# A change to a kernel

A Trainium2 kernel in raw Bass. Each change is traced through the code before it is run; then its result is given, and at the end why.

## The inputs

From the reference program:

~~~python
kernel_name = 'mk_prb_d2_jaxref_r8_4e878e'
~~~

The reference program's inputs, by name, type and shape:

~~~text
L0_attn_x: float32 [16, 512, 128]
L0_attn_W_DQ: float32 [64, 8]
L0_attn_W_UQ: float32 [8, 64]
L0_attn_W_DKV: float32 [128, 8]
L0_attn_W_UKV: float32 [16, 128]
L0_attn_W_QR: float32 [64, 8]
L0_attn_W_KR: float32 [64, 8]
L0_attn_W_O: float32 [8, 8]
L0_attn_q_norm_w: float32 [8]
L0_attn_k_norm_w: float32 [8]
L0_ffn_W_r: float32 [128, 128]
L0_ffn_W_k: float32 [128, 128]
L0_ffn_W_v: float32 [128, 128]
L0_ffn_mu_r: float32 [128]
L0_ffn_mu_k: float32 [128]
L1_attn_w_qkv: float32 [128, 384]
L1_attn_w_proj: float32 [128, 128]
L1_attn_b_proj: float32 [128]
L1_ffn_fc1_A: float32 [32, 128, 64]
L1_ffn_fc1_B: float32 [32, 64, 512]
L1_ffn_fc2_A: float32 [32, 512, 64]
L1_ffn_fc2_B: float32 [32, 64, 128]
L1_ffn_fc1_logits: float32 [32]
L1_ffn_fc2_logits: float32 [32]
~~~

## The kernel

This version passes the check below. Parts that the changes do not touch are left out, as marked.

~~~python
import collections
import math
from contextlib import ExitStack
from itertools import zip_longest
import numpy as np
import concourse.bass as bass
from concourse import mybir
F32 = mybir.dt.float32
BF16 = mybir.dt.bfloat16
I32 = mybir.dt.int32
U16 = mybir.dt.uint16
ALU = mybir.AluOpType
ACT = mybir.ActivationFunctionType
AX_X = mybir.AxisListType.X
P = 128
NB, T, D = 16, 512, 128
H, HD = 16, 8
NT = T // P
G = 4
NG = H // G
FF = 512
NF = FF // P
PRIM, RANK = 32, 64
NC = PRIM * RANK // P
VW = 32
SCALE = float(HD) ** -0.5
LN_EPS = 1e-5
RMS_EPS = 1.1920929e-07
NEG = -1e30
TWO_ONES = 1.0 + 0x3F80 / 2.0 ** 23
PHI = (1.0 + math.sqrt(5.0)) / 2.0
GELU_C, GELU_K = 0.7978845608028654, 0.044715
Q_PARTS = (0, 0, 1, 0, 1, 2)
K_PARTS = (0, 1, 0, 2, 1, 0)
TERMS = len(Q_PARTS)
BROW = 48
BIAS_ROWS = 4 * 3
MROW = BROW + BIAS_ROWS
KROWS = MROW + 2
E, HALF = 2, P // 2
STACK_DMAS = 2 * E * TERMS
MROW_DMAS = 2
FIRST, LAST = -2, NB
COMPOSE_FROM = 24
ST_BANKS, MAX_BANKS = 2, 4
PACKS = {
    0: (((0, 0),), ((2, 0), (2, 2)), ((0, 1),), ((1, 0), (3, 0)), ((0, 2),), ((1, 1), (3, 1)), ((0, 3),),
        ((2, 1), (2, 3)), ((1, 2), (3, 2)), ((1, 3), (3, 3))),
    1: tuple(((kt, j),) for kt in range(NT) for j in (1, 0, 3, 2)),
}
TILES = [[(p, pack, tile) for p, pack in enumerate(PACKS[layer]) for tile in pack] for layer in range(2)]
PACK_ROWS = len(PACKS[0])
EXPS = [len(PACKS[layer]) for layer in range(2)]
def beside_tiles(layer):
    seen, order = collections.Counter(), []
    for _, _, (kt, j) in TILES[layer]:
        e, qt = 1 - j % E, NT - 1 - kt
        order.append((e + E * seen[e, qt], qt))
        seen[e, qt] += 1
    return order
BESIDE = [beside_tiles(layer) for layer in range(2)]
def max_blocks(i):
    _, pack, tile = TILES[0][i]
    qt = BESIDE[0][i][1]
    if qt == 1:
        column, diagonal = 2 * P * pack.index(tile), (P, 3 * P)
    elif qt == NT - 1:
        column, diagonal = 0, (3 * P,)
    else:
        column, diagonal = (0 if qt == 2 else 3 * P), (2 * P, 3 * P)
    return column, (diagonal if tile == pack[-1] else None)
def max_column(j, qt):
    return 2 * NT * (j % E) + NT * (j // E) + qt
def place(layer, kt, j):
    if layer == 1:
        return G * kt + j, 0, T
    width = T - P * kt
    row, column = {0: (j, 0), 1: (G + j, 0), 3: (G + j, T - P), 2: (2 * G + j % 2, 2 * P * (j // 2))}[kt]
    return row, column, width
WORK_USES = {
    0: {"OT0": (1, 0, -1), "MT0": (4, 0, 0), "FR": (6, 1, 1), "FK": (8, 0, 1), "FV": (13, 0, 1),
        "OT1": (16, 0, -1), "XT": (19, 0, 2), "MT1": (20, 0, 0), "PJ0": (22, 0, 2), "PJ1": (24, 1, 2),
        "PJ2": (28, 0, 2), "PJ3": (31, 0, 2), "OT2": (34, 0, 0), "MT2": (37, 2, 0), "FT": (40, 0, 1),
        "QT": (46, 0, 2), "OT3": (49, 0, 0), "KT": (51, 0, 2), "MT3": (57, 1, 1)},
# ... lines 85 to 89 left out
OTHER_WORK = {
    0: {"MIX": (0, 1), "LN": (4, 2), "NORM": (7, 2), "VALUES": (15, 1), "POST": (21, -1), "STORE": (22, -1),
        "SQUARE": (32, 2), "MEAN": (34, 2), "ROOT": (38, 2), "SCALE_QK": (43, 2)},
    1: {"LN": (4, 2), "NORM": (16, 2), "BESIDE": (22, -1), "STORE": (32, -1)},
}
USES = [sorted(((n, use[2]) for n, use in WORK_USES[layer].items()), key=lambda n: WORK_USES[layer][n[0]][0])
        for layer in range(2)]
def bf16_parts(x):
    parts, left = [], np.asarray(x, np.float64)
    for _ in range(3):
        bits = left.astype(np.float32).view(np.uint32)
        bits = ((bits + 0x7FFF + ((bits >> 16) & 1)) >> 16).astype(np.uint32)
        parts.append(bits.astype(np.uint16))
        left = left - (bits << 16).view(np.float32).astype(np.float64)
    return parts
def position_tables():
# ... lines 106 to 111 left out
    def sign_bits(x):
        return np.where(x > 0, 0x3F80, np.where(x < 0, 0xBF80, 0)).astype(np.uint16)
# ... lines 114 to 116 left out
    for n, (query, key) in enumerate(((g * g, -f1 * p), (g, -f2 * p)), start=2):
        q_rows[3 * n:3 * n + 3], k_rows[3 * n:3 * n + 3] = sign_bits(query), bf16_parts(key)
    near = np.exp(-np.abs(pos[:, None] - pos[None, :])) + np.float32(1e-8)
    near = near.astype(np.float64) / np.exp((f1 + f2 * g)[None, :] * (p[:, None] - p[None, :]) * SCALE)
    near = np.stack([near[P * b:P * b + P, P * b:P * b + P].T for b in range(NT)], axis=1)
    return order, q_rows, k_rows, near.astype(np.float32)
class Body:
    def __init__(self, layer, number, i=None):
        self.layer, self.number, self.i = layer, number, i
        self.beside = None
    def has(self, off):
        return 0 <= self.number + off < NB
    def parity(self, off):
        return (self.number + off) % 2
    def due(self, name, slot):
        at = {**WORK_USES[self.layer], **OTHER_WORK[self.layer]}[name]
        return at[0] == slot and self.has(at[-1])
    def out(self, name, slot, more=0):
        at, later, off = WORK_USES[self.layer][name]
        return at + later + more == slot and self.has(off)
    def after(self, name, slot, later):
        at, off = OTHER_WORK[self.layer][name]
        return at + later == slot and self.has(off)
    def count(self, per, extra=0, off=0):
        fixed = per * (self.number + off) + extra
        return fixed if self.i is None else self.i * (2 * per) + fixed
    def packs(self, layer, u, number, off=0):
        return EXPS[layer] * (NG * (self.number + off) + u) + number
    def use(self, name):
        table = USES[self.layer]
        before = sum(1 for n in range(FIRST, self.number) for _, off in table if 0 <= n + off < NB)
        for n, off in table:
            if n == name:
                break
            before += self.has(off)
        return before if self.i is None else self.i * (2 * len(table)) + before
    def other_layers_uses(self, name):
        other = self.beside
        slot = WORK_USES[self.layer][name][0] + (other.layer == 0)
        table = USES[other.layer]
        before = sum(1 for n in range(FIRST, other.number) for _, off in table if 0 <= n + off < NB)
        return before + sum(1 for n, off in table if WORK_USES[other.layer][n][0] < slot and other.has(off))
def run(body):
    for _ in body:
        pass
def run_first_layer(eng, body):
    for n in range(FIRST + 2, LAST - 1):
        run(body(Body(0, n)))
def run_both_layers(body, n):
    old, new = Body(0, LAST - 1 + n), Body(1, FIRST + n)
    old.beside, new.beside = new, old
    for _ in zip_longest(body(old), body(new)):
        pass
def run_second_layer(eng, body):
    for n in range(FIRST + 2, LAST + 1):
        run(body(Body(1, n)))
def wait(eng, sem, value):
    if not isinstance(value, int) or value > 0:
        eng.wait_ge(sem, value)
def wait_apart(eng, sem, value, passed):
    if not isinstance(value, int):
        eng.wait_ge(sem, value)
        eng.sem_inc(passed, 1)
    elif value > 0:
        eng.wait_ge(sem, value)
def build(nc, a, out):
    x_in = a["L0_attn_x"]
    x1_dram = nc.dram_tensor("x1_between_layers", (NB, T, D), F32).ap()
    parts_dram = nc.dram_tensor("parts_scratch", (2, 3, P, T), BF16).ap()
# ... lines 186 to 193 left out
    with ExitStack() as ctx:
        def sb(name, shape, dt=F32):
            return ctx.enter_context(nc.sbuf_tensor(name, shape, dt))
        def sem(name):
            return ctx.enter_context(nc.semaphore(name))
        s1 = ctx.enter_context(nc.psum_tensor("scores_for_max", [P, MAX_BANKS, T], F32))
        st = ctx.enter_context(nc.psum_tensor("scores_transposed", [P, ST_BANKS, T], F32))
        acc = ctx.enter_context(nc.psum_tensor("pv_acc", [P, T], F32))
        work = ctx.enter_context(nc.psum_tensor("work", [P, T], F32))
        stacks = sb("stacks", [P, 2, 2, H // E * T], BF16)
        qs = [stacks[:, p, 0, :].rearrange("p (h n) -> p h n", h=H // E) for p in range(2)]
        ks = [stacks[:, p, 1, :].rearrange("p (h n) -> p h n", h=H // E) for p in range(2)]
        stage_a2 = sb("stage_a2", [P, NC * FF])
        probs = sb("probs", [P, 2 * PACK_ROWS, T])
# ... lines 208 to 210 left out
        xnT = sb("xnT", [P, 2, T + 1])
        x_tile = sb("x_tile", [P, NT, D])
        xn = sb("xn", [P, NT, D])
        x_res = sb("x_res", [P, NT, D])
        x_new = sb("x_new", [P, NT, D])
# ... lines 216 to 224 left out
        stats = sb("stats", [P, NT, 6])
        mv = sb("mv", [P, NT, 2])
        rstd = sb("rstd", [P, NT])
        sqr = sb("sqr", [P, NT, 2 * P])
        ssq = sb("ssq", [P, NT * 32])
        rrms = sb("rrms", [P, NT * 32])
        maxs = sb("maxs", [P, 2, G * NT])
        msp = sb("msp", [P, 2, G * NT], BF16)
        mT = sb("mT", [2 * G * NT, P], BF16)
        rsum = sb("rsum", [P, NT, G])
# ... lines 235 to 266 left out
        setup_pe = sem("setup_pe")
        setup_pool = sem("setup_pool")
        rep_chain = sem("rep_chain")
        passed = sem("passed")
        ready = sem("ready")
        S = []
        for layer in range(2):
            S.append({n: sem(f"{n}_{layer}") for n in (
# ... lines 275 to 278 left out
                "vals_done",
                "red_done", "msplit", "ln", "xn_done", "mix_done", "rms", "rest_done",
                "beside_done", "rec", "gelu", "hidden_done",
                "part2_done", "post",
                "pow_ln", "kact_done", "masked", "emul_pool", "k_done", "slots_moved")})
        block = ctx.enter_context(nc.Block())
        ENGINES = 5
        SETUP_LOADS, LATER_LOADS = 18, 10
        def border(eng, n):
            eng.drain().then_inc(ready, 1)
            eng.wait_ge(ready, ENGINES * n)
# ... lines 290 to 293 left out
        def load_for_compose(eng, n):
            stage, name = compose_loads[n]
            eng.dma_start(stage.rearrange("p (c n) -> p c n", c=NC),
                          a[name].rearrange("(c p) n -> p c n", p=P)).then_inc(compose_in[n], 16)
        @block.sync
        def _(sp):
# ... lines 300 to 321 left out
            def body(B):
                s, layer = S[B.layer], B.layer
                def load_stack(side):
                    wait_apart(sp, s["parts_stored"], B.count(32, 32, 1), passed)
                    wait_apart(sp, s["st_ready"], B.count(NG * EXPS[layer], 0), passed)
                    dst = (qs, ks)[side][B.parity(1)]
                    for t, part in enumerate((Q_PARTS, K_PARTS)[side]):
                        heads = parts_dram[side, part].rearrange("(h e d) n -> e d h n", e=E, d=HD)
                        for e in range(E):
                            row = HALF * e + HD * t
                            sp.dma_start(dst[row:row + HD, :, :], heads[e]).then_inc(s["stack_loaded"], 16)
                def load_x(off):
                    wait_apart(sp, s["xn_done"], B.count(NT, 0, off), passed)
                    sp.dma_start(x_tile[:], x_src[layer][B.count(1, off)].rearrange("(t p) f -> p t f", p=P)
                                 ).then_inc(s["x_loaded"], 16)
                for u in range(NG):
                    if u == 0 and B.number == FIRST:
                        load_x(2)
                    off = (u + 1) // NG
                    nu = (u + 1) % NG
                    if B.has(off):
                        wait_apart(sp, s["work_taken"], B.use(f"MT{u}") + 1, passed)
                        for part in range(2):
                            sp.dma_start(
                                qs[B.parity(off)][MROW + part::HALF, G // E * nu:G // E * nu + G // E, :]
                                .rearrange("e j (x n) -> e (j x) n", n=P),
                                mT[2 * NT * E * part:2 * NT * E * (part + 1), :]).then_inc(s["mrow_loaded"], 16)
                    if u == 0 and B.has(-1):
                        if layer == 0:
                            wait(sp, s["post"], B.count(2, 0, -1))
                        elif B.has(-2):
                            sp.wait_ge(s["work_taken"], Body(1, B.number - 1).use("PR") + 1)
                        sp.dma_start(x_res[:], x_src[layer][B.count(1, -1)].rearrange("(t p) f -> p t f", p=P)
                                     ).then_inc(s["res_loaded"], 16)
                    if u < 2 and B.has(1) and (layer == 1 or u == 0):
                        load_stack(u)
                        if layer == 0:
                            load_stack(1)
                    if u == 2 and B.has(3):
                        load_x(3)
                    if u == 3 and B.has(2):
                        wait_apart(sp, s["stack_loaded"], B.count(16 * STACK_DMAS, 0, 2), passed)
                        for side in range(2):
                            wait_apart(sp, s["part2_done"], B.count(2, side + 1, 2), passed)
                            sp.dma_start(parts_dram[side].rearrange("a f n -> f a n"), parts[:, side]
                                         ).then_inc(s["parts_stored"], 16)
                    yield
# ... lines 369 to 377 left out
            run(first)
            sp.wait_ge(setup_pool, 5)
            run(body(Body(0, FIRST + 1)))
            run_first_layer(sp, body)
            old = S[0]
            sp.wait_ge(old["xn_done"], NT * NB)
            sp.wait_ge(old["x_stored"], 16 * NT * (LAST - 2))
            sp.wait_ge(old["stack_loaded"], 16 * STACK_DMAS * NB)
# ... lines 386 to 401 left out
        def _(pe):
# ... lines 403 to 414 left out
            def compose_first(slot):
                c = (slot - COMPOSE_FROM) // 2
                if slot < COMPOSE_FROM or slot % 2 or c >= NC:
                    return
                if c == 0:
                    pe.wait_ge(setup_dve, 6)
                    pe.wait_ge(compose_in[1], 16)
                last = mm(st[:, 0, :], stage_a1[:, P * c:P * c + P], stage_b1[:, FF * c:FF * c + FF],
                          start=(c == 0), stop=(c == NC - 1))
                if c == NC - 1:
                    last.then_inc(setup_pe, 1)
            def compose_second(slot):
                f, c = slot // NC, slot % NC
                if slot == 0:
                    pe.wait_ge(setup_dve, 7)
                    pe.wait_ge(compose_in[2], 16)
                last = mm(st[:, 1, P * f:P * f + P], stage_a2[:, FF * c + P * f:FF * c + P * f + P],
                          stage_b2[:, P * c:P * c + P], start=(c == 0), stop=(c == NC - 1))
                if slot == NF * NC - 1:
                    last.then_inc(setup_pe, 1)
            def body(B):
                s, layer = S[B.layer], B.layer
                def claim(name):
                    wait(pe, s["work_taken"], B.use(name))
                    if B.beside:
                        wait(pe, S[B.beside.layer]["work_taken"], B.other_layers_uses(name))
                def taken_out(name):
                    pe.wait_ge(s["work_taken"], B.use(name) + 1)
# ... lines 443 to 459 left out
                def scores_t(u, i):
# ... lines 461 to 463 left out
                    if (kt, j) == pack[0]:
                        wait(pe, s["exp_done"], B.packs(layer, u, number) - ST_BANKS + 1)
                    q0 = P * kt if layer == 0 else 0
                    column = place(layer, kt, j)[1]
# ... lines 468 to 471 left out
                    if (kt, j) == pack[-1]:
                        last.then_inc(s["st_ready"], 1)
                def scores_max(off, su, i):
                    if su == 0 and i == 0:
                        pe.wait_ge(s["stack_loaded"], B.count(16 * STACK_DMAS, 16 * STACK_DMAS, off))
# ... lines 477 to 480 left out
                    if tile == pack[0]:
                        wait(pe, s["red_done"], before - MAX_BANKS + 1)
                    j, qt = BESIDE[layer][i]
                    bank, column = s1[:, before % MAX_BANKS, :], 0
# ... lines 485 to 507 left out
                def other(slot):
# ... lines 509 to 517 left out
                    if B.due(f"MT{u}", slot):
                        claim(f"MT{u}")
                        pe.wait_ge(s["msplit"], B.count(2 * NG, 2 * mu_ + 2, mo))
                        tr(work[0:2 * G * NT, 0:P // 2].bitcast(BF16), msp[:].rearrange("p a b -> p (a b)"),
                           identb[:]).then_inc(full, 1)
                    if B.due("XT", slot):
                        claim("XT")
                        pe.wait_ge(s["xn_done"], B.count(NT, NT, 2))
                        for t in range(NT):
                            last = tr(work[:, P * t:P * t + P], xn[:, t, :], ident[:])
# ... lines 528 to 561 left out
                    else:
                        for f in range(NF):
                            if B.due(f"H{f}", slot):
                                claim(f"H{f}")
                                mm(work[:], w1[:, P * f:P * f + P], xnT[:, B.parity(1), 1:T + 1],
                                   start=True, stop=True).then_inc(full, 1)
                        if B.due("AT", slot):
                            claim("AT")
                            taken_out("OT1")
                            for t in range(NT):
                                last = tr(work[:, P * t:P * t + P], att[:, t, :], ident[:])
                            last.then_inc(full, 1)
                        if B.due("PR", slot):
                            claim("PR")
                            taken_out("AT")
# ... lines 577 to 579 left out
                            last.then_inc(full, 1)
                        if B.due("VP", slot):
                            claim("VP")
                            for t in range(NT):
# ... lines 584 to 597 left out
                        for side, name in enumerate(("QT", "KT")):
                            if B.due(name, slot):
                                claim(name)
                                if side == 0:
# ... lines 602 to 604 left out
                for u in range(NG):
                    for kt in range(NT):
                        pvo, pu = (-1, NG - 1) if u == 0 else (0, u - 1)
                        if B.has(pvo):
                            pv(pvo, pu, kt)
                        so, su = (0, u + 2) if u < 2 else (1, u - 2)
                        for j in range(NT):
                            if B.has(0):
                                scores_t(u, 4 * kt + j)
                            if B.has(so):
                                scores_max(so, su, 4 * kt + j)
                            other(16 * u + 4 * kt + j)
                            yield
# ... lines 618 to 625 left out
            run_both_layers(body, 0)
            pe.wait_ge(S[0]["red_done"], NG * EXPS[0] * NB)
            run_both_layers(body, 1)
            border(pe, 1)
# ... lines 630 to 632 left out
        def _(act):
# ... lines 634 to 640 left out
            def body(B):
                s, layer = S[B.layer], B.layer
                full, taken = s["work_full"], s["work_taken"]
                def filled(name):
                    act.wait_ge(full, B.use(name) + 1)
                def other(slot):
                    u = slot // 16
                    mo, mu_ = (u + 1) // NG, (u + 1) % NG
                    if B.out(f"MT{u}", slot):
                        filled(f"MT{u}")
                        wait(act, s["mrow_loaded"], B.count(NG * 16 * MROW_DMAS, 16 * MROW_DMAS * mu_, mo))
                        fn(mT[:], work[0:2 * G * NT, 0:P // 2].bitcast(BF16), ACT.Copy).then_inc(taken, 1)
                    if B.out("XT", slot):
# ... lines 654 to 660 left out
                    if layer == 0:
# ... lines 662 to 667 left out
                        for t in range(NT):
                            if B.out(f"PJ{t}", slot):
# ... lines 670 to 672 left out
                                fn(big[:, t, :], work[:], ACT.Copy).then_inc(taken, 1)
                        if B.due("VALUES", slot):
                            wait(act, s["pv_done"], B.count(NG * NT, 0))
                            fn(vals[:, B.parity(1), :, :, 0:HD],
                               big[:, :, 3 * P:4 * P].rearrange("p t (h d) -> p t h d", h=H), ACT.Copy
                               ).then_inc(s["vals_done"], 1)
                        if B.out("FT", slot):
                            filled("FT")
                            if B.has(-1):
                                act.wait_ge(s["post"], B.count(2, 2, -1))
                            fn(ffn[:, B.parity(1)].rearrange("p t d -> p (t d)"), work[:], ACT.Copy, scale=0.5
                               ).then_inc(taken, 1)
                        if B.due("SQUARE", slot):
                            act.wait_ge(taken, B.use("PJ3") + 1)
                            fn(sqr[:], big[:, :, 0:2 * P], ACT.Square).then_inc(s["sq_done"], 1)
                        if B.due("ROOT", slot):
                            act.wait_ge(s["rms"], B.count(4, 3, 2))
                            fn(rrms[:], ssq[:], ACT.Sqrt).then_inc(s["root_done"], 1)
                    else:
# ... lines 692 to 708 left out
                        if B.out("Y", slot):
                            filled("Y")
                            if B.has(-1):
                                act.wait_ge(s["beside_done"], B.count(2, 2, -1))
                            fn(ffn[:, B.parity(1)].rearrange("p t d -> p (t d)"), work[:], ACT.Copy
                               ).then_inc(taken, 1)
                def first_part(side):
                    filled(("QT", "KT")[side])
                    wait(act, s["parts_stored"], B.count(32, 0, 2))
                    fn(parts[:, side, 0, :], work[:], ACT.Copy).then_inc(s["part0_done"], 1)
                def second_part(side):
                    act.wait_ge(taken, B.use(("QT", "KT")[side]) + 1)
                    fn(parts[:, side, 1, :], rest[:, side], ACT.Copy).then_inc(s["part1_done"], 1)
                for u in range(NG):
                    for kt in range(NT):
                        for j in range(G):
                            number, pack, tile = TILES[layer][4 * kt + j]
                            if B.has(0) and tile == pack[-1]:
                                if layer == 0 and number == 0:
                                    wait(act, s["pv_done"], B.count(NG * NT, NT * (u - 1)))
                                if layer == 1 and j == 0:
                                    wait(act, s["pv_done"], B.count(NG * NT, NT * (u - 1) + kt + 1))
                                act.wait_ge(s["st_ready"], B.count(NG * EXPS[layer], EXPS[layer] * u + number + 1))
                                row = place(layer, *tile)[0] + (PACK_ROWS * (u % 2) if layer == 0 else 0)
                                fn(probs[:, row, :], st[:, B.packs(layer, u, number) % ST_BANKS, :], ACT.Exp, scale=SCALE
                                   ).then_inc(s["exp_done"], 1)
                            eo, eu = (-1, NG - 1) if u == 0 else (0, u - 1)
                            if j == 1 and kt == NT - 1 and B.has(eo):
                                act.wait_ge(s["pv_done"], B.count(NG * NT, NT * eu + NT, eo))
                                if B.has(-1 if u < 2 else 0):
                                    filled(f"OT{u}")
                                fn(accS[:], acc[:], ACT.Copy).then_inc(s["acc_taken"], 1)
                            other(16 * u + 4 * kt + j)
                            yield
            run(body(Body(0, FIRST)))
            act.wait_ge(setup_pool, 5)
            run(body(Body(0, FIRST + 1)))
            act.wait_ge(stage_free, 3)
# ... lines 747 to 755 left out
        def _(dve):
            v = nc.vector
            def weigh(l):
                dve.wait_ge(compose_in[3 * l], 16)
                rows = (stage_a1, stage_b2)[l].rearrange("p (c n) -> p c n", c=NC)
                v.tensor_tensor(rows, rows, lcol[:, l, :].unsqueeze(2).broadcast_to([P, NC, P]),
                                ALU.mult).then_inc(setup_dve, 1)
            def set_up():
                dve.wait_ge(setup_in, 16 * SETUP_LOADS)
# ... lines 765 to 773 left out
                for l in range(2):
                    last = v.reduce_max(lst[:, l, 0:1], lall[:, l, :], AX_X)
                last.then_inc(rep_chain, 1)
                dve.wait_ge(rep_chain, 1)
                for l in range(2):
                    last = v.tensor_scalar(lst[:, l, 1:2], lst[:, l, 0:1], -1.0, None, ALU.mult)
                last.then_inc(setup_dve, 1)
                dve.wait_ge(setup_act, 2)
# ... lines 782 to 785 left out
                for l in range(2):
                    for two, rows in enumerate((slice(0, 64), slice(64, P))):
                        own = lall[rows, l, :].rearrange("p (c two) -> p two c", two=2)[:, two, :]
                        last = v.tensor_scalar(lcol[rows, l, :], own, lst[rows, l, 3:4], None, ALU.mult)
                last.then_inc(rep_chain, 1)
                dve.wait_ge(rep_chain, 3)
                dve.wait_ge(setup_pe, 2)
                v.tensor_tensor(wcat[:], s1[:, 0, :].rearrange("p (a n) -> p a n", a=4),
                                blocks[:].unsqueeze(1).broadcast_to([P, 4, P]), ALU.mult)
                v.tensor_tensor(normw[:, 1, :], normw[:, 0, :], normw[:, 1, :], ALU.mult).then_inc(rep_chain, 1)
                dve.wait_ge(rep_chain, 4)
                other_map = wcat[:, 2, :].rearrange("p (h d) -> p h d", h=H)
                v.tensor_tensor(other_map, other_map, normw[:, 0, :].unsqueeze(1).broadcast_to([P, H, HD]), ALU.mult)
                v.memset(xnT[:, :, 0:1], 0.0).then_inc(setup_dve, 1)
                weigh(0)
            def before_second_body():
                weigh(1)
                dve.wait_ge(later_in, 16 * LATER_LOADS)
                v.tensor_scalar(mu[:, 2:4], mu[:, 0:2], -1.0, 1.0, ALU.mult, ALU.add).then_inc(rep_chain, 1)
                dve.wait_ge(rep_chain, 5)
            def after_second_body():
                dve.wait_ge(setup_pe, 3)
                v.tensor_copy(w1[:], st[:, 0, :]).then_inc(stage_free, 1)
                dve.wait_ge(setup_pe, 4)
                v.tensor_scalar(w2[:].rearrange("p f d -> p (f d)"), st[:, 1, :], 0.5, None, ALU.mult
                                ).then_inc(stage_free, 1)
                v.memset(vals[:, 1], 0.0).then_inc(rep_chain, 1)
                dve.wait_ge(rep_chain, 6)
                v.memset(vals[:, 1, :, :, HD:HD + 1].rearrange("p t h d -> p (t h) d"), 1.0
                         ).then_inc(stage_free, 1)
            def body(B):
                s, layer = S[B.layer], B.layer
                full, taken = s["work_full"], s["work_taken"]
                def filled(name):
                    dve.wait_ge(full, B.use(name) + 1)
                def taken_out(name):
                    dve.wait_ge(taken, B.use(name) + 1)
                def link(op, name, per, n, off):
                    op.then_inc(s[name], 1)
                    dve.wait_ge(s[name], B.count(per, n, off))
                def first(u, kt):
                    mo, mu_ = (u + 1) // NG, (u + 1) % NG
                    if kt == 0 and B.has(mo):
                        m = maxs[:, mu_ % 2, :]
                        dve.wait_ge(s["red_done"], B.packs(layer, mu_ + 1, 0, mo))
                        link(v.tensor_scalar(msp[:, 0, :], m, -1.0, None, ALU.mult),
                             "msplit", 2 * NG, 2 * mu_ + 1, mo)
                        v.scalar_tensor_tensor(out=msp[:, 1, :], in0=m, scalar=-1.0, in1=msp[:, 0, :],
                                               op0=ALU.mult, op1=ALU.subtract).then_inc(s["msplit"], 1)
                def other(slot):
                    u = slot // 16
                    oo, ou = (-1, u + 2) if u < 2 else (0, u - 2)
                    if B.out(f"OT{u}", slot):
                        filled(f"OT{u}")
                        heads = work[:].rearrange("p (t j c) -> p t j c", t=NT, j=G)
                        link(v.reciprocal(rsum[:], heads[:, :, :, HD]), "rec", NG, ou + 1, oo)
                        if ou == 0 and layer == 0 and B.has(oo - 1):
                            dve.wait_ge(s["post"], B.count(2, 2, oo - 1))
                        v.tensor_tensor(
                            att[:, :, G * HD * ou:G * HD * (ou + 1)].rearrange("p t (j d) -> p t j d", j=G),
                            heads[:, :, :, 0:HD], rsum[:].unsqueeze(3).broadcast_to([P, NT, G, HD]),
                            ALU.mult).then_inc(taken, 1)
                    if B.due("LN", slot):
                        dve.wait_ge(s["x_loaded"], B.count(16, 16, 2))
                        for t in range(NT):
                            last = v.bn_stats(stats[:, t, :], x_tile[:, t, :])
                        last.then_inc(s["ln"], 1)
                        wait_apart(dve, s["ln"], B.count(3, 1, 2), passed)
                        for t in range(NT):
                            last = v.bn_aggr(mv[:, t, :], stats[:, t, :])
                        link(last, "ln", 3, 2, 2)
                        v.tensor_scalar(mv[:, :, 1], mv[:, :, 1], LN_EPS, None, ALU.add).then_inc(s["ln"], 1)
                    if B.due("NORM", slot):
                        dve.wait_ge(s["pow_ln"], B.count(1, 1, 2))
                        for t in range(NT):
                            v.tensor_scalar(xn[:, t, :], x_tile[:, t, :], mv[:, t, 0:1], rstd[:, t:t + 1],
                                            ALU.subtract, ALU.mult).then_inc(s["xn_done"], 1)
                    for side, name in enumerate(("QT", "KT")):
                        if B.out(name, slot, 1):
                            leave_rest(side)
                    if layer == 0:
                        if B.due("MIX", slot):
                            xt = xnT[:, B.parity(1), :]
                            for n, mix in enumerate((fa, fb)):
                                link(v.tensor_scalar(mix[:], xt[:, 1:T + 1], mu[:, n:n + 1], None, ALU.mult),
                                     "mix_done", 4, 2 * n + 1, 1)
                                v.scalar_tensor_tensor(out=mix[:], in0=xt[:, 0:T], scalar=mu[:, 2 + n:3 + n],
                                                       in1=mix[:], op0=ALU.mult, op1=ALU.add
                                                       ).then_inc(s["mix_done"], 1)
                        if B.out("FV", slot):
                            filled("FV")
                            v.scalar_tensor_tensor(out=fa[:], in0=fc[:], scalar=1.0, in1=work[:],
                                                   op0=ALU.add, op1=ALU.mult).then_inc(taken, 1)
                        if B.due("MEAN", slot):
                            dve.wait_ge(s["sq_done"], B.count(1, 1, 2))
                            link(v.reduce_sum(ssq[:].rearrange("p (t x) -> p t x", t=NT),
                                              sqr[:].rearrange("p t (x d) -> p t x d", d=HD), AX_X),
                                 "rms", 4, 1, 2)
                            link(v.tensor_scalar(ssq[:], ssq[:], 1.0 / HD, RMS_EPS, ALU.mult, ALU.add),
                                 "rms", 4, 2, 2)
                            v.reciprocal(ssq[:], ssq[:]).then_inc(s["rms"], 1)
                        if B.due("SCALE_QK", slot):
                            dve.wait_ge(s["root_done"], B.count(1, 1, 2))
                            qk = big[:, :, 0:2 * P].rearrange("p t (x d) -> p t x d", d=HD)
                            v.tensor_tensor(qk, qk, rrms[:].rearrange("p (t x) -> p t x", t=NT)
                                            .unsqueeze(3).broadcast_to([P, NT, 2 * H, HD]), ALU.mult
                                            ).then_inc(s["rms"], 1)
                    else:
                        for f in range(NF):
                            if B.out(f"H{f}", slot, 1):
                                gelu_inner(f)
                            if B.out(f"H{f}", slot, 3):
                                gelu_outer(f)
                        if B.out("PR", slot):
                            filled("PR")
                            dve.wait_ge(s["beside_done"], B.count(2, 2, -1))
                            wait(dve, s["x_stored"], B.count(16 * NT, 0, -1))
                            v.tensor_tensor(x_new[:].rearrange("p t d -> p (t d)"), work[:],
                                            x_res[:].rearrange("p t d -> p (t d)"), ALU.add).then_inc(taken, 1)
                def leave_rest(side):
                    filled(("QT", "KT")[side])
                    dve.wait_ge(s["part0_done"], B.count(2, side + 1, 2))
                    v.tensor_tensor(rest[:, side], work[:], parts[:, side, 0, :], ALU.subtract).then_inc(taken, 1)
                def gelu_inner(f):
                    taken_out(f"H{f}")
                    v.scalar_tensor_tensor(out=fb[:], in0=fa[:], scalar=1.0, in1=fd[:], op0=ALU.add,
                                           op1=ALU.mult).then_inc(s["gelu"], 1)
                def gelu_outer(f):
                    dve.wait_ge(s["tanh_done"], B.count(NF, f + 1, 1))
                    v.scalar_tensor_tensor(out=big[:, f, :], in0=fc[:], scalar=1.0, in1=fd[:],
                                           op0=ALU.add, op1=ALU.mult).then_inc(s["hidden_done"], 1)
                for u in range(NG):
                    for kt in range(NT):
                        first(u, kt)
                        so, su = (0, u + 2) if u < 2 else (1, u - 2)
                        for j in range(NT):
                            m = NT * kt + j
                            number, pack, tile = TILES[layer][m]
                            if B.has(so) and layer == 0 and tile == pack[-1]:
                                dve.wait_ge(s["s1_ready"], B.packs(0, su, number + 1, so))
                                bank = s1[:, B.packs(0, su, number, so) % MAX_BANKS, :]
                                jh, qt = BESIDE[0][m]
                                column = max_column(jh, qt)
                                if qt == 1:
                                    v.reduce_max(maxs[:, su % 2, column - NT:column + 1:NT],
                                                 bank.rearrange("p (b n) -> p b n", b=2), AX_X
                                                 ).then_inc(s["red_done"], 1)
                                elif qt == 0:
                                    wide = max_column(jh, 2)
                                    v.reduce_max(maxs[:, su % 2, wide:wide + 1], bank[:, 0:3 * P], AX_X)
                                    v.reduce_max(maxs[:, su % 2, column:column + 1], bank[:, 3 * P:T], AX_X
                                                 ).then_inc(s["red_done"], 1)
                                else:
                                    v.reduce_max(maxs[:, su % 2, column:column + 1], bank, AX_X
                                                 ).then_inc(s["red_done"], 1)
                            if B.has(so) and layer == 1 and j % 2 == 1:
                                dve.wait_ge(s["s1_ready"], B.packs(1, su, m + 1, so))
                                column = max_column(*BESIDE[1][m - 1])
                                bank = (B.packs(1, su, m, so) - 1) % MAX_BANKS
                                v.reduce_max(maxs[:, su % 2, :].rearrange("p (e x) -> p e x", e=E)[:, :, column],
                                             s1[:, bank:bank + 2, :], AX_X).then_inc(s["red_done"], 2)
                            other(16 * u + 4 * kt + j)
                            yield
            for slot, _ in enumerate(body(Body(0, FIRST))):
                if slot == OTHER_WORK[0]["NORM"][0]:
                    set_up()
            before_second_body()
            run(body(Body(0, FIRST + 1)))
            after_second_body()
            run_first_layer(dve, body)
            dve.wait_ge(S[0]["part2_done"], 2 * NB)
            run_both_layers(body, 0)
            dve.wait_ge(S[0]["work_taken"], Body(0, LAST).use("OT0"))
            run_both_layers(body, 1)
            border(dve, 1)
            run_second_layer(dve, body)
            border(dve, 2)
        @block.gpsimd
        def _(pool):
            g = nc.gpsimd
            g.memset(half[:], -0.5).then_inc(setup_pool, 1)
            pool.wait_ge(setup_pool, 1)
            g.memset(a_batch[:], T)
            def clear_first_buffers():
                g.memset(vals[:, 0], 0.0).then_inc(setup_pool, 1)
                g.memset(stacks[:, :, 0, :].bitcast(F32), 0.0).then_inc(setup_pool, 1)
                g.memset(stacks[:, :, 1, :].bitcast(F32), TWO_ONES).then_inc(setup_pool, 1)
                pool.wait_ge(setup_pool, 4)
                g.memset(vals[:, 0, :, :, HD:HD + 1].rearrange("p t h d -> p (t h) d"), 1.0).then_inc(setup_pool, 1)
                pool.wait_ge(setup_pool, 5)
            def body(B):
                s, layer = S[B.layer], B.layer
                def third_part(side):
                    pool.wait_ge(s["part1_done"], B.count(2, side + 1, 2))
                    g.tensor_tensor(parts[:, side, 2, :], rest[:, side], parts[:, side, 1, :],
                                    ALU.subtract).then_inc(s["part2_done"], 1)
                def store():
                    first = B.i is None and B.number == 1
                    if not first:
                        wait(pool, s["x_stored"], B.count(16 * NT, 0, -1))
                        g.tensor_tensor(slots_now[:, layer, :], slots_now[:, layer, :], a_batch[:], ALU.add
                                        ).then_inc(s["slots_moved"], 1)
                        wait_apart(pool, s["slots_moved"], B.count(1, 0, -1), passed)
                    if layer == 0:
                        pool.wait_ge(s["post"], B.count(2, 2, -1))
                    else:
                        pool.wait_ge(s["work_taken"], B.use("PR") + 1)
                    for t in range(NT):
                        g.indirect_dma_start(x_dst[layer],
                                             bass.IndirectOffsetOnAxis(slots_now[:, layer, t:t + 1], 0),
                                             x_new[:, t, :], None).then_inc(s["x_stored"], 16)
                def other(slot):
                    if B.due("STORE", slot):
                        store()
                    if B.after("LN", slot, 1):
                        pool.wait_ge(s["ln"], B.count(3, 3, 2))
                        g.tensor_tensor(rstd[:], mv[:, :, 1], half[:, 0:NT], ALU.pow).then_inc(s["pow_ln"], 1)
                    if layer == 0:
                        if B.out("FK", slot, 1):
                            pool.wait_ge(s["work_taken"], B.use("FK") + 1)
                            g.tensor_tensor(fd[:], fd[:], fd[:], ALU.mult).then_inc(s["kact_done"], 1)
                        if B.due("POST", slot):
                            pool.wait_ge(s["work_taken"], B.use("OT1") + 1)
                            pool.wait_ge(s["res_loaded"], B.count(16, 16, -1))
                            wait(pool, s["x_stored"], B.count(16 * NT, 0, -1))
                            g.tensor_tensor(x_new[:], x_res[:], att[:], ALU.add).then_inc(s["post"], 1)
                            pool.wait_ge(s["post"], B.count(2, 1, -1))
                            g.tensor_tensor(x_new[:], x_new[:], ffn[:, B.parity(-1)], ALU.add
                                            ).then_inc(s["post"], 1)
                        if B.after("SCALE_QK", slot, 1):
                            pool.wait_ge(s["rms"], B.count(4, 4, 2))
                            k = big[:, :, P:2 * P]
                            kh = k.rearrange("p t (h d) -> p t h d", h=H)
                            g.tensor_tensor(kh, kh, normw[:, 1, :].unsqueeze(1).unsqueeze(1)
                                            .broadcast_to([P, NT, H, HD]), ALU.mult).then_inc(s["k_done"], 1)
                            pool.wait_ge(s["k_done"], B.count(2, 1, 2))
                            g.tensor_tensor(k, k, big[:, :, 2 * P:3 * P], ALU.add).then_inc(s["k_done"], 1)
                    else:
                        if B.due("BESIDE", slot):
                            pool.wait_ge(s["res_loaded"], B.count(16, 16, -1))
                            g.tensor_tensor(x_res[:], x_res[:], ffn[:, B.parity(-1)], ALU.add
                                            ).then_inc(s["beside_done"], 1)
                            pool.wait_ge(s["beside_done"], B.count(2, 1, -1))
                            g.tensor_tensor(x_res[:], x_res[:], bproj[:].unsqueeze(1).broadcast_to([P, NT, D]),
                                            ALU.add).then_inc(s["beside_done"], 1)
                    for side, name in enumerate(("QT", "KT")):
                        if B.out(name, slot, 3):
                            third_part(side)
                def mask(off, u, kt):
                    exps = max(n for n, pack in enumerate(PACKS[0]) if (kt, G - 1) in pack) + 1
                    wait_apart(pool, s["exp_done"], B.count(NG * EXPS[0], EXPS[0] * u + exps, off), passed)
                    row, column, width = place(0, kt, 0)
                    row += PACK_ROWS * (u % 2)
                    if kt == 2:
                        diag = probs[:, row:row + G // 2, :].rearrange("p a (b n) -> p (a b) n", n=width)[:, :, 0:P]
                    else:
                        diag = probs[:, row:row + G, column:column + P]
                    g.affine_select(out=diag, in_=diag, compare_op=ALU.is_ge, fill=0.0, base=0,
                                    pattern=[[0, G], [1, P]], channel_multiplier=-1).then_inc(s["masked"], 1)
                for u in range(NG):
                    for kt in range(NT):
                        if layer == 0:
                            mo, mu_ = (-1, NG - 1) if u == 0 else (0, u - 1)
                            if kt < NT - 1 and B.has(mo):
                                mask(mo, mu_, kt + 1)
                            if kt == NT - 1 and B.has(0):
                                mask(0, u, 0)
                        if B.has(0) and layer == 1:
                            pool.wait_ge(s["exp_done"], B.count(64, 16 * u + 4 * kt + 4))
                            diag = probs[:, G * kt:G * kt + G, P * kt:P * kt + P]
                            g.tensor_tensor(diag, diag, near_bias[:, kt, :].unsqueeze(1).broadcast_to([P, G, P]),
                                            ALU.mult).then_inc(s["emul_pool"], 1)
                        for j in range(G):
                            other(16 * u + 4 * kt + j)
                            yield
            for slot, _ in enumerate(body(Body(0, FIRST))):
                if slot == OTHER_WORK[0]["NORM"][0]:
                    clear_first_buffers()
            run(body(Body(0, FIRST + 1)))
            pool.wait_ge(later_in, 16 * LATER_LOADS)
            run_first_layer(pool, body)
            run_both_layers(body, 0)
            run_both_layers(body, 1)
            border(pool, 1)
            run_second_layer(pool, body)
            border(pool, 2)
def kernel(**inputs):
    import numpy as _np
# ... lines 1074 to 1093 left out
    send["ident"] = _np.eye(P, dtype=_np.float32)
    send["causal"] = _np.where(n[None, :] > n[:, None], NEG, 0.0).astype(_np.float32)
    send["blocks"] = (n[None, :] // HD == n[:, None] // HD).astype(_np.float32)
    pos = _np.mod(_np.arange(T, dtype=_np.float32) * _np.float32((1.0 + _np.sqrt(5.0)) / 2.0), _np.float32(1.0))
    send["ebias"] = (_np.exp(-_np.abs(pos[:, None] - pos[None, :])) + _np.float32(1e-8)).astype(_np.float32)
    nc = _bacc.Bacc("TRN2", target_bir_lowering=False, num_devices=1)
    arrays, args = {}, {}
    for name, value in send.items():
        value = _np.ascontiguousarray(value)
        arrays[f"in_{name}_dram"] = value
        args[name] = nc.dram_tensor(f"in_{name}_dram", value.shape, _mybir.dt.from_np(value.dtype),
                                    kind="ExternalInput").ap()
    out = nc.dram_tensor("out_0_dram", (NB, T, D), _mybir.dt.float32, kind="ExternalOutput").ap()
# ... lines 1107 to 1110 left out
~~~

## The check

Each version is built for the chip and then run in the instruction-level simulator with its race detector on. The run must end, and the outputs must be finite and agree with the reference within bounds. A version can fail by a data race, a semaphore race, a deadlock, NaN or inf, wrong values, a read of memory that it has not written, or a refusal by the build. The simulator fills memory that was never written with NaN and refuses most reads of bytes that still belong to an earlier tile.

## Change 1, to the kernel above

~~~diff
--- before.py
+++ after.py
@@ -42,7 +42,7 @@
 MROW_DMAS = 2
 FIRST, LAST = -2, NB
 COMPOSE_FROM = 24
-ST_BANKS, MAX_BANKS = 2, 4
+ST_BANKS, MAX_BANKS = 3, 3
 PACKS = {
     0: (((0, 0),), ((2, 0), (2, 2)), ((0, 1),), ((1, 0), (3, 0)), ((0, 2),), ((1, 1), (3, 1)), ((0, 3),),
         ((2, 1), (2, 3)), ((1, 2), (3, 2)), ((1, 3), (3, 3))),
@@ -828,10 +828,8 @@
                     if kt == 0 and B.has(mo):
                         m = maxs[:, mu_ % 2, :]
                         dve.wait_ge(s["red_done"], B.packs(layer, mu_ + 1, 0, mo))
-                        link(v.tensor_scalar(msp[:, 0, :], m, -1.0, None, ALU.mult),
-                             "msplit", 2 * NG, 2 * mu_ + 1, mo)
-                        v.scalar_tensor_tensor(out=msp[:, 1, :], in0=m, scalar=-1.0, in1=msp[:, 0, :],
-                                               op0=ALU.mult, op1=ALU.subtract).then_inc(s["msplit"], 1)
+                        link(v.tensor_copy(msp[:, 0, :], m), "msplit", 2 * NG, 2 * mu_ + 1, mo)
+                        v.tensor_tensor(msp[:, 1, :], m, msp[:, 0, :], ALU.subtract).then_inc(s["msplit"], 1)
                 def other(slot):
                     u = slot // 16
                     oo, ou = (-1, u + 2) if u < 2 else (0, u - 2)
@@ -938,12 +936,12 @@
                                 else:
                                     v.reduce_max(maxs[:, su % 2, column:column + 1], bank, AX_X
                                                  ).then_inc(s["red_done"], 1)
-                            if B.has(so) and layer == 1 and j % 2 == 1:
+                            if B.has(so) and layer == 1:
                                 dve.wait_ge(s["s1_ready"], B.packs(1, su, m + 1, so))
-                                column = max_column(*BESIDE[1][m - 1])
-                                bank = (B.packs(1, su, m, so) - 1) % MAX_BANKS
-                                v.reduce_max(maxs[:, su % 2, :].rearrange("p (e x) -> p e x", e=E)[:, :, column],
-                                             s1[:, bank:bank + 2, :], AX_X).then_inc(s["red_done"], 2)
+                                column = max_column(*BESIDE[1][m])
+                                v.reduce_max(maxs[:, su % 2, column:column + 1],
+                                             s1[:, B.packs(1, su, m, so) % MAX_BANKS, :], AX_X
+                                             ).then_inc(s["red_done"], 1)
                             other(16 * u + 4 * kt + j)
                             yield
             for slot, _ in enumerate(body(Body(0, FIRST))):
@@ -969,7 +967,7 @@
             def clear_first_buffers():
                 g.memset(vals[:, 0], 0.0).then_inc(setup_pool, 1)
                 g.memset(stacks[:, :, 0, :].bitcast(F32), 0.0).then_inc(setup_pool, 1)
-                g.memset(stacks[:, :, 1, :].bitcast(F32), TWO_ONES).then_inc(setup_pool, 1)
+                g.memset(stacks[:, :, 1, :].bitcast(F32), -TWO_ONES).then_inc(setup_pool, 1)
                 pool.wait_ge(setup_pool, 4)
                 g.memset(vals[:, 0, :, :, HD:HD + 1].rearrange("p t h d -> p (t h) d"), 1.0).then_inc(setup_pool, 1)
                 pool.wait_ge(setup_pool, 5)
~~~

### Trace

1. The hunks in order.
 - (a) `ST_BANKS, MAX_BANKS = 3, 3`: resizes PSUM tensors `st` and `s1`, and alters the moduli and waits on `exp_done` and `red_done`.
 - (b) `first`: `msp[:, 0]` becomes a copy of `m`, and `msp[:, 1]` becomes `m - msp[:, 0]`; `msplit` is still incremented twice.
 - (c) Layer 1 reduces one s1 bank per slot; `red_done` rises by 1 instead of 2 on odd slots.
 - (d) The key half of `stacks` is filled with `-TWO_ONES` instead of `TWO_ONES`, seen as F32 over BF16.

2. PSUM space for (a). `s1` is [128, 3, 512] F32, or 3 banks; `st` is 3, `acc` 1 and `work` 1. The total is 8 banks of 2 KiB, which is exactly 16 KiB per partition, as before (4+2+1+1). The setup uses that can be seen are `s1[:, 0, :]`, `st[:, 0, :]` and `st[:, 1, :]`, all inside the new sizes. Some set-up lines are left out and are not guessed at.

3. Does the ring over `st` still order PE against ACT? PE issues `wait(pe, s["exp_done"], B.packs(layer, u, number) - ST_BANKS + 1)`. For pack 0 the value is -2, for pack 2 it is 0, and for pack 3 it is 1: pack 3 goes to bank 0, last read by exp 0, which made `exp_done` 1. A middle trip is pack 25, bank 1: the wait is 23, so exps 0..22 are done, and exp 22 used bank 1. The last layer 0 pack is 639, bank 0: the wait is 637, and exp 636 used bank 0. ACT reads `st[:, B.packs(...) % ST_BANKS, :]`, the same modulus. The PE destination line is left out. The ring is sound where printed.

4. The same for `s1` in layer 0. PE waits `before - MAX_BANKS + 1` on `red_done`: pack 3 in bank 0 waits for 1, the reduction of pack 0. In the qt == 0 branch two `reduce_max` instructions read one bank and only the second increments. The Trainium skill's PSUM page requires that accesses by different engines to one bank and quadrant be kept apart. The VectorE queue is strict FIFO and the next op starts after the pipe empties unless it is not held, so the second op's completion follows the first's reads. That pair is printed unchanged, and the new modulus does not alter its counting. DVE's bank is `B.packs(0, su, number, so) % MAX_BANKS`, consistent with a ring of three.

5. Could three banks deadlock? At the first tile of pack p, PE needs the reduction of pack p-3. DVE performs that at the slot of the last tile of pack p-3, which is earlier than PE's slot. Those of DVE's earlier `other` waits that are on `full` need increments that PE issues at or before the same slot (`at + later + more == slot`, with later at least 0). PE's waits for these reductions therefore point only to earlier slots, and no cycle appears among these waits.

6. Layer 1 reduction (c), with EXPS[1] = 16. At u = 2 of Body(1, -1), so = 1 and su = 0. For m = 0 the wait is `s1_ready >= 1`, bank 0, output `maxs[:, 0, column:column+1]`, `red_done` 1. For m = 3 the bank is 0 and PE waited for `red_done >= 1`. For m = 15 the bank is 0 and `red_done` becomes 16. In `first`, `red_done >= B.packs(layer, mu_ + 1, 0, mo)` is 16 for mu_ = 0, which agrees. The old two-bank slice `bank:bank + 2` would have run over the end of a ring of three; it is gone. Columns come from `max_column(*BESIDE[1][m])`. TILES[1] visits j = 1, 0, 3, 2, so for kt = 0 e is 0, 1, 0, 1 and qt = 3, giving columns 3, 19, 7, 23. Each of the 32 head and block columns in a unit pair is... corrected count: `maxs` has G * NT = 16 columns per su.

7. That column range needs rechecking. `max_column` is `2 * NT * (j % E) + NT * (j // E) + qt` with NT = 4, so e = 1 adds 8, not 16. The columns are 3, 11, 7, 15 for kt = 0, and 2, 10, 6, 14 for kt = 1. All 16 columns below 16 are filled once. No fault.

8. Layer handover of `s1`. Body(1, -2) has no batch at off 0 or 1, so the first layer 1 score is in `run_both_layers(body, 1)`. Before that comes `pe.wait_ge(S[0]["red_done"], NG * EXPS[0] * NB)`, which is 640. For `st`, layer 1's first use is Body(1, 0), after `border(pe, 1)`. Both are closed by those lines.

9. Hunk (b). `v.tensor_copy(msp[:, 0, :], m)` is F32 to BF16 in SBUF, legal on VectorE. `link` waits for `msplit` before the subtract reads `msp[:, 0]`. The values become +hi and +lo of the maximum, where before they were -hi and `-m - (-hi)` = -lo. So the query rows MROW and MROW + 1 now carry +m, and the sign must come from the key rows, which should be -1.

10. Hunk (d) supplies those key rows. Does anything else write them? `load_stack` writes `dst[row:row + HD]` with row = HALF * e + HD * t, t to 5, so rows 0..47 of each half. The bias rows are 48..59. MROW = 60, and the `mT` DMA writes only `qs[...][MROW + part::HALF, ...]`. No printed line writes key rows 60 and 61 except the memset; lines of the sync body are left out.

11. What bytes does `-TWO_ONES` leave? `TWO_ONES` = 1.0 + 0x3F80 / 2^23 has exponent 127 and mantissa 0x3F80, so its bits are 0x3F803F80, two bf16 values of 0x3F80 = 1.0. Negation sets only bit 31: 0xBF803F80. The high half is 0xBF80 = -1.0; the low half stays 0x3F80 = +1.0. Viewed as BF16, the row reads +1, -1, +1, -1 along the key index n. It is not -1 throughout.

12. Follow it into the scores. For key n odd, the matmul adds -(hi + lo) = -m, as wanted. For key n even it adds +m. So `Exp` with `scale=SCALE` gives exp(SCALE·(s - m)) on odd keys and exp(SCALE·(s + m)) on even ones. The relative weight of even keys is wrong by exp(2·SCALE·m). Normalisation by `rsum` divides both by one sum and cannot remove it. For m = 4 and SCALE = 0.354 the factor is about 17. Every layer 0 row with more than one key is affected, and layer 1 too unless an unseen line rewrites the rows.

13. Finite or not? Overflow needs SCALE·(s + m) above about 88, so m above about 124. Layer 0 queries and keys are RMS-normalised over 8 values, so their scores are around 8 times the weights. Finite is likelier; layer 1 scores are not bounded by printed lines. Unused bias rows meet zero query rows (`stacks[:, :, 0, :]` set to 0.0), so their sign does not matter.

14. Weighing. The rings, counts and columns hold. The sign flip by one F32 negation is certain on every schedule and corrupts the softmax of both layers. The forecast is finite, wrong outputs, with a small chance of overflow.

Verdict before the run: it gives wrong values (chance of passing: 3 in 100).

### Result

The version produced NaN or inf.

~~~text
NonfiniteError: dt.float32@scores_transposed_set:[[1536, 128], [1, 512]]_acted has 7 nonfinite elements, 0.01068115234375%
~~~

## Trying a fix

Steps 11 and 12 found it; only step 13's leaning to finite was off. The 7 nonfinite elements lie in `scores_transposed`, row step 1536 = 3 * 512, under `ACT.Exp`: maxima added on even keys. The repair needs -1.0 in both halves, bits 0xBF80BF80, from the one `memset`.

~~~diff
--- before.py
+++ after.py
@@ -968,5 +968,5 @@
                 g.memset(vals[:, 0], 0.0).then_inc(setup_pool, 1)
                 g.memset(stacks[:, :, 0, :].bitcast(F32), 0.0).then_inc(setup_pool, 1)
-                g.memset(stacks[:, :, 1, :].bitcast(F32), -TWO_ONES).then_inc(setup_pool, 1)
+                g.memset(stacks[:, :, 1, :].bitcast(F32), -(1.0 + 0xBF80 / 2.0 ** 23)).then_inc(setup_pool, 1)
                 pool.wait_ge(setup_pool, 4)
                 g.memset(vals[:, 0, :, :, HD:HD + 1].rearrange("p t h d -> p (t h) d"), 1.0).then_inc(setup_pool, 1)
~~~

The new immediate is exact in F32, with sign 1, exponent 127 and mantissa 0xBF80, so every key element reads -1.0 and both parts of the maximum are subtracted. No count, size or semaphore changes. The risk lies in left-out lines: key bias rows that rely on the fill of +1.0, or a PE destination that does not follow `ST_BANKS` or `MAX_BANKS`. Both look unlikely, so a pass is expected. Chance of passing: 90 in 100.

The patched version passed the check.

The run confirms that -1.0 in both halves cures the fault, and change 1 is kept whole; the patched version was not run on a chip. Restoring both signs in `first` with `TWO_ONES` would also mend it. "only step 13's leaning to finite was off" is too narrow: step 14 repeats it, and step 6 has wrong columns. "lie in `scores_transposed`" is loose: the message names the activated values, which `ACT.Exp` makes from the scores in `st`, and it does not say on which keys they fall. "every key element reads -1.0" holds for the fill; `load_stack` overwrites rows 0 to 47 of each half.

## Why change 1 failed

Negating an F32 flips bit 31 alone, so of two packed bf16 values only the high one changes sign. This follows from the F32 view of BF16 `stacks`. Before the change the negated `msp` parts met a fill whose halves agreed in sign.

A chip would be harmed: the bit pattern in the code gives half the keys the wrong weight there too (not run).

The trace in hindsight. Steps 11 and 12 reached the cause. Step 13 chose the wrong outcome: "Layer 0 queries and keys are RMS-normalised over 8 values, so their scores are around 8 times the weights. Finite is likelier".

That bound was assumed. Printed Pool code adds an unnormalised slice after the normalisation: `g.tensor_tensor(k, k, big[:, :, 2 * P:3 * P], ALU.add)`. The `BIAS_ROWS` may add position terms as well; the lines that load them, and so the layers they serve, are left out. The threshold of m about 124 also took s no larger than m. In layer 0, `mask` runs `affine_select` only after `exp_done`, so keys of a diagonal block that the mask will drop are still exponentiated. Their s need not stay below m if `scores_max`, whose masking lines are left out, keeps them out of the maximum.

The count went unweighed too: 640 layer 0 and 1,024 layer 1 exps of 65,536 elements each, where one overflow ends the run. Step 13 admitted that layer 1 was unbounded, yet step 14 gave overflow only "a small chance".

Step 6 stands once step 7 corrects its columns to 3, 11, 7, 15. The bank and `red_done` counts also hold when recounted from the printed code, and the patched version, which keeps both rings of three and the reduction of one bank per slot, passed with them.

To carry over. When a fill packs two bf16 values into one F32 word, write out both halves after any sign change. When the softmax shift then has the wrong sign for some keys, look for overflow in `Exp` before settling on finite wrong values.
